# A change to a kernel

A Trainium2 kernel in raw Bass. Each change is traced through the code before it is run; then its result is given, and at the end why.

## The inputs

From the reference program:

~~~python
kernel_name = 'mk_seq_preln_d4_jaxref_r8_19bf1b'
~~~

The reference program's inputs, by name, type and shape:

~~~text
L0_attn_hidden_states: float32 [4, 1024, 128]
L0_attn_Wq: float32 [128, 128]
L0_attn_bq: float32 [128]
L0_attn_Wk: float32 [128, 128]
L0_attn_bk: float32 [128]
L0_attn_Wv: float32 [128, 128]
L0_attn_bv: float32 [128]
L0_attn_Wo: float32 [128, 128]
L0_attn_bo: float32 [128]
L0_ffn_gate_w: float32 [8, 128]
L0_ffn_w_up: float32 [8, 384, 128]
L0_ffn_w_down: float32 [8, 128, 192]
L0_ffn_sg_gate: float32 [192, 128]
L0_ffn_sg_up: float32 [192, 128]
L0_ffn_sg_down: float32 [128, 192]
L1_attn_w_qkv: float32 [384, 128]
L1_attn_w_o: float32 [128, 128]
L1_ffn_router_w: float32 [8, 128]
L1_ffn_W1: float32 [8, 128, 512]
L1_ffn_b1: float32 [8, 512]
L1_ffn_W2: float32 [8, 512, 128]
L1_ffn_b2: float32 [8, 128]
L2_attn_W_in: float32 [128, 512]
L2_attn_conv_w: float32 [256, 4]
L2_attn_conv_b: float32 [256]
L2_attn_W_x: float32 [256, 96]
L2_attn_W_dt: float32 [64, 256]
L2_attn_b_dt: float32 [256]
L2_attn_A_log: float32 [256, 16]
L2_attn_D: float32 [256]
L2_attn_W_out: float32 [256, 128]
L2_ffn_Wg: float32 [16, 128]
L2_ffn_W1: float32 [16, 128, 128]
L2_ffn_W2: float32 [16, 64, 128]
L2_ffn_Ws1: float32 [128, 256]
L2_ffn_Ws2: float32 [128, 128]
L3_attn_Win: float32 [128, 768]
L3_attn_conv_w: float32 [256, 4]
L3_attn_conv_b: float32 [256]
L3_attn_Wx: float32 [256, 192]
L3_attn_Wdt: float32 [64, 256]
L3_attn_bdt: float32 [256]
L3_attn_A_log: float32 [256, 128]
L3_attn_D: float32 [256]
L3_attn_ln_g: float32 [256]
L3_attn_ln_b: float32 [256]
L3_attn_Wout: float32 [256, 128]
L3_attn_res_scale: float32 [1]
L3_ffn_W_fc: float32 [512, 128]
L3_ffn_W_proj: float32 [128, 512]
~~~

## The kernel

This version passes the check below. Parts that the changes do not touch are left out, as marked.

~~~python
from contextlib import ExitStack
import numpy as np
import concourse.bass as bass
from concourse import mybir
from concourse.alu_op_type import AluOpType as ALU
ACT = mybir.ActivationFunctionType
F32 = mybir.dt.float32
BF16 = mybir.dt.bfloat16
AX = mybir.AxisListType
P = 128
BATCH, SEQ = 4, 1024
TOK = BATCH * SEQ
CH = 512
NCH = TOK // CH
# ... lines 15 to 25 left out
class Stage:
    def __init__(self, nc, name):
        self.nc, self.name, self.ctx, self.sems = nc, name, ExitStack(), []
# ... lines 29 to 31 left out
        for sem in self.sems:
            self.nc.sync.sem_clear(sem)
        self.ctx.close()
    def sb(self, name, shape, dt=F32):
        return self.ctx.enter_context(self.nc.sbuf_tensor(f"{self.name}_{name}", shape, dt))
    def ps(self, name, shape, dt=F32):
        return self.ctx.enter_context(self.nc.psum_tensor(f"{self.name}_{name}", shape, dt))
    def sem(self, name):
        self.sems.append(self.ctx.enter_context(self.nc.semaphore(f"{self.name}_{name}")))
        return self.sems[-1]
class Weights:
    def __init__(self, nc, g, name, items, at=0):
        self.here = g.ctx.enter_context(nc.semaphore(f"{name}_here"))
        self.tiles, self.moves = {}, []
        for key, shape, source in items:
            size = int(np.prod(shape[1:]))
            flat = g.area[0:shape[0], at:at + size]
            names = "abc"[:len(shape) - 1]
            sizes = dict(zip(names[1:], shape[2:]))
            self.tiles[key] = flat if len(shape) == 2 else flat.rearrange(f"p ({' '.join(names)}) -> p {' '.join(names)}", **sizes)
            self.moves.append((self.tiles[key], source))
            at += size
        self.end, self.all = at, 16 * len(items)
    def load(self, sp):
        for tile, source in self.moves:
            sp.dma_start(tile, source, allow_slow_non_contiguous=True).then_inc(self.here, 16)
def chunk(c):
# ... lines 59 to 66 stand in the diff
            self.sq, small = room
        else:
# ... lines 69 to 111 stand in the diff
    def scalar(self, act):
        def square(c):
# ... lines 114 to 120 stand in the diff
            act.activation(self.log[m][rows, :], self.var_ps[m][rows, :], ACT.Ln, bias=self.g.eps[rows, :]).then_inc(self.log_done, 1)
            act.wait_ge(self.log_done, m + 1)
            act.activation(self.inv[m][rows, :], self.log[m][rows, :], ACT.Exp, scale=-0.5).then_inc(self.inv_done, 1)
# ... lines 124 to 142 stand in the diff
        xin, over = s.sb("xin", [P, NT, P]), s.sb("over", [P, P])
        ps = s.ps("ps", [P, NCH, CH])
# ... lines 145 to 151 stand in the diff
            @block.sync
            def _(sp):
                sp.dma_start(g.ident[:, :], ident).then_inc(const_in, 16)
                for i in range(4):
# ... lines 156 to 159 left out
            def _(pool):
                pool.memset(g.eps[:, :], EPS).then_inc(ready, 1)
                pool.memset(g.ones[:, :], 1.0).then_inc(ready, 1)
                pool.memset(g.mean[:, :], 1.0 / P).then_inc(ready, 1)
                pool.memset(over[:, :], 1.0 / P).then_inc(ready, 1)
                pool.wait_ge(ready, 4)
                pool.wait_ge(const_in, 16)
                pool.tensor_tensor(g.centre[:, :], g.ident[:, :], over[:, :], ALU.subtract).then_inc(ready, 1)
                pool.tensor_copy(g.ident_b[:, :], g.ident[:, :]).then_inc(ready, 1)
                pool.wait_ge(ready, 6)
            @block.tensor
            def _(pe):
                pe.wait_ge(const_in, 16)
                pe.wait_ge(ready, 6)
                for t in range(NT):
                    if t % q == 0:
                        pe.wait_ge(x_in[t // q], 16)
                    mm = pe.transpose(ps[:, t // 4, (t % 4) * P:(t % 4 + 1) * P], xin[:, t, :], g.ident[:, :])
# ... lines 178 to 185 left out
            def _(act):
                act.wait_ge(ready, 6)
                norm.scalar(act)
            @block.vector
            def _(dve):
                for c in range(NCH):
                    dve.wait_ge(turned, c + 1)
                    dve.tensor_copy(g.xT[:, c * CH:(c + 1) * CH], ps[:, c, :]).then_inc(copied, 1)
                dve.wait_ge(copied, NCH)
                norm.vector(dve)
def pair_norm_stage(nc, g, name, tiles, gain):
    src = dst = tiles
    k = len(tiles)
    with Stage(nc, name) as s:
# ... lines 200 to 202 left out
        ps = s.ps("ps", [P, 8, CH])
        bank = lambda i: ps[:, i, :]
        mean_ps, var_ps = [bank(i) for i in range(3)], [bank(3), bank(4)]
        spread = [[bank(i) for i in (5, 6, 7, 0)], [bank(i) for i in (1, 2, 3, 4)]]
        w_ready, mean_ready, centred, squared = (s.sem(x) for x in ("w_ready", "mean_ready", "centred", "squared"))
        var_ready, log_done, inv_done, inv_spread, scaled, table = (
            s.sem(x) for x in ("var_ready", "log_done", "inv_done", "inv_spread", "scaled", "table"))
        cols = lambda c: slice(c * CH, (c + 1) * CH)
        group = lambda q: slice(32 * q, 32 * q + 32)
        with nc.Block() as block:
# ... lines 213 to 216 left out
            def _(pe):
                def mean(c):
                    if c >= 3:
                        pe.wait_ge(centred, k * (c - 2))
# ... lines 221 to 223 left out
                def variance(m):
                    pe.wait_ge(squared, 4 * k * (m + 1))
                    for i in range(k):
                        for q in range(4):
                            mm = pe.matmul(var_ps[m][group(q), :], mean_w[:, 0:32], sq[:, i, cols(4 * m + q)],
                                           start=i == 0, stop=i == k - 1)
                    mm.then_inc(var_ready, 1)
                def broadcast(m):
                    pe.wait_ge(inv_done, m + 1)
                    if m == 0:
                        pe.wait_ge(centred, k * 7)
                    else:
                        pe.wait_ge(centred, k * NCH)
                    for q in range(4):
                        mm = pe.matmul(spread[m][q], g.ident[group(q), 32 * q:32 * q + 1].to_broadcast([32, P]),
                                       inv[group(q), m, :], start=True, stop=True)
                    mm.then_inc(inv_spread, 1)
# ... lines 241 to 250 left out
            def _(dve):
                def scale(m):
                    dve.wait_ge(inv_spread, m + 1)
                    for q in range(4):
                        for i in range(k):
                            x = dst[i][:, cols(4 * m + q)]
                            dve.scalar_tensor_tensor(out=x, in0=x, scalar=gain.tiles["lg"][:, i:i + 1],
                                                     in1=spread[m][q], op0=ALU.mult, op1=ALU.mult).then_inc(scaled, 1)
                for c in range(NCH):
                    dve.wait_ge(mean_ready, c + 1)
                    for i in range(k):
                        dve.tensor_tensor(dst[i][:, cols(c)], src[i][:, cols(c)], mean_ps[c % 3], ALU.subtract).then_inc(centred, 1)
                dve.wait_ge(centred, k * NCH)
# ... lines 264 to 266 left out
                dve.wait_ge(scaled, k * NCH)
            @block.scalar
            def _(act):
                def square(c):
                    for i in range(k):
                        act.wait_ge(centred, k * c + i + 1)
                        act.activation(sq[:, i, cols(c)], dst[i][:, cols(c)], ACT.Square).then_inc(squared, 1)
                def inverse_root(m):
                    act.wait_ge(var_ready, m + 1)
                    act.activation(log[:, m, :], var_ps[m], ACT.Ln, bias=g.eps[:, :]).then_inc(log_done, 1)
                    act.wait_ge(log_done, m + 1)
                    act.activation(inv[:, m, :], log[:, m, :], ACT.Exp, scale=-0.5).then_inc(inv_done, 1)
# ... lines 279 to 286 left out
def store_stage(nc, g, out):
    with Stage(nc, "store") as s:
        y = s.sb("y", [P, NT, P])
        ps = s.ps("ps", [P, NCH, CH])
        turned, copied, stored = s.sem("turned"), s.sem("copied"), s.sem("stored")
# ... lines 292 to 318 left out
def qkv_stage(nc, g, name, w, vsb, stacks, tiles, stored, first_here, rope, ahead):
    qst, kst = tiles
    ITEMS = 2 * NCH
    with Stage(nc, name) as s:
# ... lines 323 to 327 left out
        ps, v_ps = s.ps("ps", [P, 6, CH]), s.ps("v", [P, 2, CH])
# ... lines 329 to 331 left out
        cols = lambda c: slice(c * CH, (c + 1) * CH)
# ... lines 333 to 335 left out
        with nc.Block() as block:
# ... lines 337 to 380 left out
            def _(pe):
# ... lines 382 to 390 left out
                for k in range(ITEMS):
# ... lines 392 to 395 left out
                    for r, n in enumerate((("wq", "wqr"), ("wk", "wkr"))[k % 2][:per]):
                        pe.matmul(bank(k, r), wt[n][:, :], g.xn[:, cols(k // 2)], start=True, stop=True).then_inc(prod, 1)
# ... lines 398 to 440 left out
            def _(act):
                def high(k):
# ... lines 443 to 448 left out
                    act.copy(hi(k), full[:, k % 4, :] if rope else bank(k, 0)).then_inc(hi_done, 1)
                def middle(k):
                    act.wait_ge(rest_done, k + 1)
                    act.copy(mid(k), rest[:, k % 4, :]).then_inc(mid_done, 1)
# ... lines 453 to 459 left out
def attention_stage(nc, g, name, vsb, stacks, tiles, stored, first_here, w, den, rden, scale, factor, after, blank):
    with Stage(nc, name) as s:
# ... lines 462 to 472 left out
        st = s.ps("st", [P, 3, CH])
        s1 = s.ps("s1", [P, 2, 2, CH])
        av = s.ps("av", [P, CH])
# ... lines 476 to 486 left out
        s1_moved, pool_step, moved_used = s.sem("s1_moved"), s.sem("pool_step"), s.sem("moved_used")
        LEVELS = 4
        moved = g.area[:, 4608:4608 + 2 * CH].rearrange("p (h t) -> p h t", t=CH)
# ... lines 490 to 496 stand in the diff
        own = lambda cut: cut - (cut > OFF)
        EARLY, LATE = (BATCH - 1) * PAIRS * 4, (NPAIR - 1) * 4
        by_chunk = rden.rearrange("(b h f) t -> b f h t", b=BATCH, f=2)
        cols = lambda c: slice(c * CH, (c + 1) * CH)
        with nc.Block() as block:
# ... lines 502 to 569 left out
            def _(sp):
# ... lines 571 to 579 left out
                def result(b, hp):
                    sp.wait_ge(evac, PAIRS * b + hp + 1)
                    for gr in range(4):
                        r = (2 * hp + gr // 2) * HD
                        sp.dma_start(g.xn[r:r + HD, chunk(2 * b + gr % 2)],
# ... lines 585 to 764 left out
            def _(dve):
# ... lines 766 to 812 left out
                def scale_ctx(c):
                    dve.wait_ge(inv_here[c], 16 if c < NCH - 2 else 48)
                    dve.tensor_tensor(g.xn[:, cols(c)], g.xn[:, cols(c)], rb[:, c, :], ALU.mult).then_inc(ctx_ready, 1)
                def add(c):
                    x, projected = g.xT[:, cols(c)], s1[:, c % 4 // 2, c % 2, :]
                    dve.wait_ge(proj_ready, c + 1)
                    if bo is None:
                        dve.scalar_tensor_tensor(out=x, in0=projected, scalar=factor, in1=x,
                                                 op0=ALU.mult, op1=ALU.add).then_inc(added, 1)
                    else:
                        dve.scalar_tensor_tensor(out=x, in0=projected, scalar=bo[:, :], in1=x,
                                                 op0=ALU.add, op1=ALU.add).then_inc(added, 1)
# ... lines 825 to 843 left out
                dve.wait_ge(added, NCH)
                norm.vector(dve)
def attention(nc, g, name, qkv, out, rope, scale, factor, ahead, after, blank=None):
# ... lines 847 to 849 left out
    stored = [g.ctx.enter_context(nc.semaphore(f"{name}_stored{u}")) for u in range(4)]
    first_here = g.ctx.enter_context(nc.semaphore(f"{name}_first_here"))
    with ExitStack() as kept:
        vsb = kept.enter_context(nc.sbuf_tensor(f"{name}_v", [P, NT, P], F32))
        tiles = [[kept.enter_context(nc.sbuf_tensor(f"{name}_{x}st{u}", [P, SEQ], BF16)) for u in range(4)] for x in "qk"]
# ... lines 855 to 866 left out
class Logits:
    def __init__(self, s, gate, e, banks=None):
        self.gate, self.e = gate, e
        self.gate32, self.rows = s.sb("gate32", [P, 32]), s.sb("gate_rows", [P, 2, CH])
        self.row_ps, self.tok_ps = banks or (s.ps("gate_row", [P, 2, CH]), s.ps("gate_tok", [P, 2, CH]))
        self.padded, self.rows_ready, self.rows_copied, self.logits = (
            s.sem(x) for x in ("padded", "rows_ready", "rows_copied", "logits"))
# ... lines 874 to 877 left out
    def multiply(self, pe, g, between=lambda: None):
        pe.wait_ge(self.padded, 2)
        for m in range(2):
            for q in range(4):
                c = 4 * m + q
                mm = pe.matmul(self.row_ps[32 * q:32 * q + 32, m, :], self.gate32[:, :], g.xn[:, c * CH:(c + 1) * CH],
# ... lines 884 to 891 left out
    def copy_rows(self, act):
        for m in range(2):
            act.wait_ge(self.rows_ready, m + 1)
            act.copy(self.rows[:, m, :], self.row_ps[:, m, :]).then_inc(self.rows_copied, 1)
# ... lines 896 to 903 left out
def mixture_stage(nc, g, name, route, w):
    E = 16
    wide, units = [P, NT, E], 8 * NCH
    with Stage(nc, name) as s:
# ... lines 908 to 912 left out
        held_g, held_u = s.sb("held_g", [P, NCH, CH]), s.sb("held_u", [P, NCH, CH])
        sg, h1, h = s.sb("sg", [P, 2, CH]), s.sb("h1", [P, 5, CH]), s.sb("h", [P, 4, CH])
        share, shared = s.sb("share", [P, 6, CH]), s.sb("shared", [P, 2, CH])
        ps = s.ps("ps", [P, 8, CH])
        gp, up, tps, yp = ps[:, 0:2, :], ps[:, 2:4, :], ps[:, 4:6, :], ps[:, 6:8, :]
# ... lines 918 to 921 left out
        comb_ready, turn_done, turn_copied = s.sem("comb_ready"), s.sem("turn_done"), [s.sem(f"turn_copied{i}") for i in range(2)]
        sent, share_in = [s.sem(f"sent{i}") for i in range(2)], [s.sem(f"share_in{u}") for u in range(6)]
        held_ready, held_done, shared_done = s.sem("held_ready"), s.sem("held_done"), s.sem("shared_done")
# ... lines 925 to 931 stand in the diff
                             turned[32 * j:32 * j + E, half, :].rearrange("r (c p) -> r c p", p=P)).then_inc(sent[half], 16)
        with nc.Block() as block:
            @block.sync
# ... lines 935 to 956 left out
            def _(pe):
                def hold(c):
                    if c >= 2:
                        pe.wait_ge(held_done, 2 * (c - 1))
                    pe.matmul(gp[:, c % 2, :], wg[:, 8, :], g.xn[:, cols(c)], start=True, stop=True)
                    pe.matmul(up[:, c % 2, :], wu[:, 8, :], g.xn[:, cols(c)], start=True, stop=True).then_inc(held_ready, 1)
                def widen(j):
# ... lines 964 to 968 left out
                    pe.matmul(gp[:, j % 2, :], wg[:, t, :], g.xn[:, cols(c)], start=True, stop=True).then_inc(g_ready, 1)
                    if j >= 2:
                        pe.wait_ge(h1_done, j - 1)
                    pe.matmul(up[:, j % 2, :], wu[:, t, :], g.xn[:, cols(c)], start=True, stop=True).then_inc(u_ready, 1)
# ... lines 973 to 1005 left out
            def _(dve):
# ... lines 1007 to 1011 left out
                def first(j):
                    c = j // 8
                    if j % 8 == 0:
# ... lines 1015 to 1017 left out
                        dve.tensor_tensor(shared[:, c % 2, :], held_g[:, c, :], held_u[:, c, :], ALU.mult).then_inc(shared_done, 1)
# ... lines 1019 to 1059 left out
            def _(act):
                def hold(c):
                    act.wait_ge(held_ready, c + 1)
                    act.activation(held_g[:, c, :], gp[:, c % 2, :], ACT.Silu).then_inc(held_done, 1)
                    act.copy(held_u[:, c, :], up[:, c % 2, :]).then_inc(held_done, 1)
# ... lines 1065 to 1091 left out
class Blank:
    PER = 3
    def __init__(self, nc, ctx, zero):
        self.zero = zero
        self.zeroed, self.cleared = (ctx.enter_context(nc.semaphore("f0_" + n)) for n in ("zeroed", "cleared"))
        self.sent = nc.dram_tensor("f0_sent", [PICK_SLOTS, PICK_WIDE], F32, kind="Internal").ap()
        self.by_row = self.sent.rearrange("(i p) d -> p i d", p=P)
        self.all = 16 * (PICK_SLOTS // P // self.PER)
# ... lines 1100 to 1105 left out
class Picked:
    def __init__(self, nc, ctx, blank):
        make = lambda n, shape, dt=F32: ctx.enter_context(nc.sbuf_tensor("f0_" + n, shape, dt))
        self.rows = make("rows", [P, 2 * NT * PICK_WIDE])
        self.slot = make("slot", [P, 2 * NT], mybir.dt.int32)
        self.ends, self.block_k = make("ends", [P, 8]), make("block_k", [P, PICK_BLOCKS])
        self.sent, self.blank = blank.sent, blank
        self.back = nc.dram_tensor("f0_back", [2 * TOK + PICK_SLOTS, P], F32, kind="Internal").ap()
def pick_stage(nc, g, name, w, picked):
    e, most = 8, TOK // PICK_BLOCK
    wide, both = [P, NT, e], [P, 2 * NT, e]
    n_rows = PICK_SLOTS // P
    with Stage(nc, name) as s:
# ... lines 1119 to 1131 left out
        step, turned, copied = (s.sem(x) for x in ("step", "turned", "copied"))
# ... lines 1133 to 1135 left out
        with nc.Block() as block:
# ... lines 1137 to 1149 left out
            def _(pe):
# ... lines 1151 to 1153 left out
                for t in range(NT):
                    if t % 4 == 0 and t >= 8:
                        pe.wait_ge(copied, 2 * (t // 4 - 1))
# ... lines 1157 to 1214 left out
            def _(act):
                found.copy_rows(act)
                def take(c):
                    act.wait_ge(turned, c + 1)
                    for r in range(2):
                        act.copy(rows[:, r, 4 * c:4 * c + 4, 0:P],
                                 tps[:, c % 2, :].rearrange("p (t d) -> p t d", d=P)).then_inc(copied, 1)
# ... lines 1222 to 1242 left out
def pick_glu_stage(nc, g, name, w, picked, ahead):
# ... lines 1244 to 1246 left out
    with Stage(nc, name) as s:
        own, shared = w.tiles["own"], w.tiles["shared"]
        xs = s.sb("xs", [P, 4, 3 * wide, PICK_WIDE])
        to, weight = s.sb("to", [P, n_rows], mybir.dt.int32), s.sb("weight", [P, n_rows])
# ... lines 1251 to 1257 left out
        xp, za, zb = s.ps("xp", [P, 2, CH]), s.ps("za", [P, 2, CH]), s.ps("zb", [P, 2, CH])
        rp = s.ps("rp", [P, 2, CH])
        kept = lambda x: g.ctx.enter_context(nc.semaphore(f"{name}_{x}"))
        scattered, r_sent = kept("scattered"), [kept(f"r_sent{u}") for u in range(3)]
        s_ready, s_silu, s_h, s_y, s_added = (s.sem(x) for x in ("s_ready", "s_silu", "s_h", "s_y", "s_added"))
        step, known, w_copied = s.sem("step"), s.sem("known"), s.sem("w_copied")
        x_here, tails_taken = [s.sem(f"x_here{i}") for i in range(4)], s.sem("tails_taken")
# ... lines 1265 to 1271 stand in the diff
        with nc.Block() as block:
            @block.gpsimd
            def _(pool):
                rows = picked.rows[:, :].rearrange("p (t d) -> p t d", d=PICK_WIDE)
# ... lines 1276 to 1301 left out
            def _(pe):
                def shared_up(c):
                    for t in range(2):
                        if c >= 1:
                            pe.wait_ge(s_h, 2 * (c - 1) + t + 1)
                        pe.matmul(za[:, t, :], shared[:, t, :], g.xn[:, cols(c)], start=True, stop=True)
                        pe.matmul(zb[:, t, :], shared[:, 2 + t, :], g.xn[:, cols(c)], start=True, stop=True).then_inc(s_ready, 1)
                def shared_down(c):
                    if c >= 2:
                        pe.wait_ge(s_added, c - 1)
                    for t in range(2):
                        pe.wait_ge(s_h, 2 * c + t + 1)
                        mm = pe.matmul(xp[:, c % 2, :], shared[:, 4 + t, :], h1[:, t, :], start=t == 0, stop=t == 1)
                    mm.then_inc(s_y, 1)
                def turn_x(i):
# ... lines 1317 to 1320 left out
                    for j in range(wide):
                        mm = pe.transpose(xp[:, i % 2, j * P:(j + 1) * P], xs[:, (i // 3) % 4, wide * (i % 3) + j, 0:P],
                                          g.ident[:, :])
                    mm.then_inc(x_turned, 1)
                def up(i):
# ... lines 1326 to 1330 left out
                    pe.matmul(za[:, i % 2, 0:PICK_BLOCK], wb[:, i % ring, 0:P], x, start=True, stop=True)
                    pe.matmul(za[:, i % 2, PICK_BLOCK:CH], wb[:, i % ring, 2 * P:3 * P], x, start=True, stop=True).then_inc(z_ready, 1)
                    pe.matmul(zb[:, i % 2, 0:PICK_BLOCK], wb[:, i % ring, P:2 * P], x, start=True, stop=True).then_inc(z_ready, 1)
                def down(i):
# ... lines 1335 to 1337 left out
                    for j in range(wide):
                        rows = rp[:, i % 2, j * P:(j + 1) * P]
# ... lines 1340 to 1358 left out
                banks = [za[:, 0, :], za[:, 1, :], zb[:, 0, :], zb[:, 1, :]]
                for c in range(NCH):
                    if c % 2 == 0:
                        pe.wait_ge(got_here[c // 2], 32)
                    if c >= 4:
                        pe.wait_ge(o_added, c - 3)
# ... lines 1365 to 1375 left out
            def _(act):
                for c in range(NCH):
                    for t in range(2):
# ... lines 1379 to 1381 left out
                        act.activation(sg1[:, t, :], za[:, t, :], ACT.Silu).then_inc(s_silu, 1)
                def take_weights(i):
# ... lines 1384 to 1386 left out
                    act.copy(wb[:, i % ring, :], own[:, bass.ds(first, per_expert)]).then_inc(w_copied, 1)
# ... lines 1388 to 1391 left out
                for i in range(PICK_BLOCKS):
# ... lines 1393 to 1395 left out
                    act.activation(sg1[:, i % 2, 0:PICK_BLOCK], za[:, i % 2, 0:PICK_BLOCK], ACT.Silu).then_inc(silu_done, 1)
                    act.activation(sg3[:, i % 2, :], za[0:64, i % 2, PICK_BLOCK:CH], ACT.Silu).then_inc(silu_done, 1)
# ... lines 1398 to 1401 left out
            def _(dve):
# ... lines 1403 to 1412 left out
                def shared_add(c):
                    dve.wait_ge(s_y, c + 1)
                    dve.tensor_tensor(g.xT[:, cols(c)], g.xT[:, cols(c)], xp[:, c % 2, :], ALU.add).then_inc(s_added, 1)
# ... lines 1416 to 1463 left out
                banks = [za[:, 0, :], za[:, 1, :], zb[:, 0, :], zb[:, 1, :]]
# ... lines 1465 to 1470 left out
BLOCK = 256
# ... lines 1472 to 1474 left out
class Routed:
    def __init__(self, nc, ctx):
        make = lambda n, shape, dt=F32: ctx.enter_context(nc.sbuf_tensor("f1_" + n, shape, dt))
        self.rows, self.slot = make("rows", [P, NT, WIDE]), make("slot", [P, NT], mybir.dt.int32)
        self.expert = make("expert", [P, BLOCKS], mybir.dt.int32)
        self.ends, self.block_k = make("ends", [P, 8]), make("block_k", [P, BLOCKS])
        self.b1, self.b2 = make("b1c", [P, BLOCKS, 4]), make("b2c", [P, BLOCKS])
        self.sent = nc.dram_tensor("f1_sent", [SLOTS, WIDE], F32, kind="Internal").ap()
        self.back = nc.dram_tensor("f1_back", [TOK + SLOTS, P], F32, kind="Internal").ap()
def top1_stage(nc, g, name, w, routed):
    e, bits = 8, 14
    wide = [P, NT, e]
    with Stage(nc, name) as s:
# ... lines 1488 to 1506 left out
        step, turned, copied = (s.sem(x) for x in ("step", "turned", "copied"))
# ... lines 1508 to 1513 left out
        with nc.Block() as block:
# ... lines 1515 to 1653 left out
            def _(act):
# ... lines 1655 to 1657 left out
                for c in range(NCH):
                    act.wait_ge(turned, c + 1)
                    act.copy(routed.rows[:, 4 * c:4 * c + 4, 0:P],
                             tps[:, c % 2, :].rearrange("p (t d) -> p t d", d=P)).then_inc(copied, 1)
def expert_stage(nc, g, name, w, routed, ahead):
    per, wide = 4, BLOCK // P
    groups = [range(i, min(i + 3, BLOCKS)) for i in range(0, BLOCKS, 3)]
    with Stage(nc, name) as s:
        w1, w2 = (w.tiles[x].rearrange("p t q -> p (t q)") for x in ("w1", "w2"))
        xs, to = s.sb("xs", [P, SLOTS // P, WIDE]), s.sb("to", [P, SLOTS // P], mybir.dt.int32)
# ... lines 1668 to 1675 left out
        xp, yr_ps = s.ps("xp", [P, 2, CH]), s.ps("yr_ps", [P, 2, CH])
        yp, rp = yr_ps[:, 0, 0:BLOCK], yr_ps[:, 1, 0:BLOCK]
        zp = s.ps("zp", [P, 4, CH])
        kept = lambda x: g.ctx.enter_context(nc.semaphore(f"{name}_{x}"))
        scattered, x_here = kept("scattered"), [s.sem(f"x_here{i}") for i in range(len(groups))]
        x_turned, x_copied = s.sem("x_turned"), s.sem("x_copied")
        z_ready, relu_done, y_ready, y_copied = (s.sem(x) for x in ("z_ready", "relu_done", "y_ready", "y_copied"))
        r_turned, r_copied = s.sem("r_turned"), s.sem("r_copied")
# ... lines 1684 to 1690 stand in the diff
        back = routed.back[0:TOK, :].rearrange("(t p) d -> p t d", p=P)
        at = lambda i: (slice((i % 2) * BLOCK, (i % 2 + 1) * BLOCK))
        with nc.Block() as block:
            @block.gpsimd
# ... lines 1695 to 1730 left out
            def _(pe):
                def turn_x(i):
# ... lines 1733 to 1736 left out
                    for j in range(wide):
                        mm = pe.transpose(xp[:, i % 2, j * P:(j + 1) * P], xs[:, wide * i + j, 0:P], g.ident[:, :])
                    mm.then_inc(x_turned, 1)
                def up(i):
# ... lines 1741 to 1744 left out
                    for t in range(per):
                        pe.matmul(zp[:, 2 * (i % 2) + t // 2, at(t)], wu[:, i % 4, t * P:(t + 1) * P], xt[:, i % 2, :],
# ... lines 1747 to 1756 left out
                def turn_y(i):
# ... lines 1758 to 1760 left out
                    for j in range(wide):
                        mm = pe.transpose(rp[:, j * P:(j + 1) * P], y[:, i % 2, j * P:(j + 1) * P], g.ident[:, :])
# ... lines 1763 to 1773 left out
                for c in range(NCH):
                    pe.wait_ge(got_here[c], 16)
                    if c >= 4:
                        pe.wait_ge(o_added, c - 3)
# ... lines 1778 to 1786 left out
            def _(act):
                def rows(i):
# ... lines 1789 to 1791 left out
                    act.copy(yr[:, i % 3, :, :], rp.rearrange("p (j d) -> p j d", d=P)).then_inc(r_copied, 1)
# ... lines 1793 to 1806 left out
            def _(dve):
# ... lines 1808 to 1829 left out
                def take_x(i):
# ... lines 1831 to 1833 left out
                    dve.tensor_copy(xt[:, i % 2, :], xp[:, i % 2, 0:BLOCK]).then_inc(x_copied, 1)
# ... lines 1835 to 1868 left out
        cols = lambda c: slice(c * CH, (c + 1) * CH)
# ... lines 1870 to 1950 left out
def mamba_dt_stage(nc, g, name, w, xs, dt, bcs, ahead):
    with Stage(nc, name) as s:
# ... lines 1953 to 1958 left out
        xp, vp = s.ps("xp", [96, 2, CH]), s.ps("vp", [P, 3, 2, CH])
# ... lines 1960 to 1965 left out
        cols = lambda c: slice(c * CH, (c + 1) * CH)
        sums_on_pool = lambda c: c % 2 == 0
        with nc.Block() as block:
# ... lines 1969 to 2003 left out
            def _(act):
                def take(c):
                    act.wait_ge(x_ready, c + 1)
                    act.copy(dtl[0:64, cols(c)], xp[0:64, c % 2, :]).then_inc(low_copied, 1)
                    act.copy(bcs[0:32, cols(c)], xp[64:96, c % 2, :]).then_inc(hi_done, 1)
# ... lines 2009 to 2036 left out
            def _(dve):
                for c in range(NCH):
                    dve.wait_ge(hi_done, c + 1)
                    st = lambda i: dve.wait_ge(bc_step, 4 * c + i)
                    if c >= 1:
                        st(0)
                    dve.tensor_tensor(rest[:, :], xp[64:96, c % 2, :], bcs[0:32, cols(c)], ALU.subtract).then_inc(bc_step, 1)
                    st(1)
                    dve.tensor_copy(mid[:, :], rest[:, :]).then_inc(bc_step, 1)
                    st(2)
# ... lines 2047 to 2065 left out
def mamba_scan_stage(nc, g, name, w, xs, dt, bcs, z_dram, ahead):
    with Stage(nc, name) as s:
# ... lines 2068 to 2074 left out
        hc = g.xn[:, :].rearrange("p (k t) -> p k t", t=SEQ)
        dtx, zb = s.sb("dtx", [P, 2, SEQ]), s.sb("zb", [P, 2, SEQ])
        bps, cps, yps = s.ps("bps", [P, 2, 2, CH]), s.ps("cps", [P, 2, CH]), s.ps("yps", [P, 2, CH])
        (sel_ready, a_exp, a_ready, b_ready, c_ready, c_copied, da_done, dtx_done, dbx_done, scan_done,
         hc_done, acc_done, y_used, gated, o_ready, added) = (s.sem(x) for x in (
             "sel_ready", "a_exp", "a_ready", "b_ready", "c_ready", "c_copied", "da_done", "dtx_done",
             "dbx_done", "scan_done", "hc_done", "acc_done", "y_used", "gated", "o_ready", "added"))
        z_in = [s.sem(f"z_in{u}") for u in range(2)]
        zs = z_dram.rearrange("(x p) t -> p x t", p=P)
        both = lambda ps: ps.rearrange("p f t -> p (f t)")
# ... lines 2085 to 2092 stand in the diff
                for weights in ahead:
                    weights.load(sp)
                for q in range(SEGS):
                    if q >= 2:
                        sp.wait_ge(gated, q - 1)
                    sp.dma_start(zb[:, q % 2, :], zs[:, q % 2, span(q)]).then_inc(z_in[q % 2], 16)
            @block.tensor
            def _(pe):
                def accumulate(k):
# ... lines 2102 to 2105 left out
                    for f in range(2):
                        mm = pe.matmul(yps[:, f, :], g.ident[:, :], hc[:, k % 4, f * CH:(f + 1) * CH],
                                       start=n == 0, stop=n == NS - 1)
                    mm.then_inc(acc_done, 1)
                def project(c):
                    pe.wait_ge(gated, 2 * (c // 2) + 2)
                    if c >= 6:
                        pe.wait_ge(added, c - 5)
# ... lines 2114 to 2119 left out
                for k in range(STEPS):
# ... lines 2121 to 2123 left out
                    for f in range(2):
                        mm = pe.matmul(bps[:, k % 2, f, :], sel[:, n:n + 1].to_broadcast([96, P]),
# ... lines 2126 to 2129 left out
                    for f in range(2):
                        mm = pe.matmul(cps[:, f, :], sel[:, NS + n:NS + n + 1].to_broadcast([96, P]),
# ... lines 2132 to 2152 left out
            def _(act):
# ... lines 2154 to 2158 left out
                for k in range(STEPS):
# ... lines 2160 to 2167 left out
                    act.copy(cb[:, k % 2, :], both(cps[:, :, :])).then_inc(c_copied, 1)
                norm.scalar(act)
            @block.vector
            def _(dve):
                def finish(q):
                    x = xs[:, q % 2, span(q)]
                    dve.wait_ge(acc_done, NS * (q + 1))
                    dve.scalar_tensor_tensor(out=x, in0=x, scalar=dcol[:, q % 2:q % 2 + 1], in1=both(yps[:, :, :]),
                                             op0=ALU.mult, op1=ALU.add).then_inc(y_used, 1)
                def add(c):
                    x = g.xT[:, c * CH:(c + 1) * CH]
                    dve.wait_ge(o_ready, c + 1)
                    dve.tensor_tensor(x, x, out_bank(c), ALU.add).then_inc(added, 1)
# ... lines 2181 to 2200 left out
                dve.wait_ge(added, NCH)
                norm.vector(dve)
            @block.gpsimd
            def _(pool):
                def gate(q):
# ... lines 2206 to 2208 left out
                    pool.tensor_tensor(y, y, zb[:, q % 2, :], ALU.mult).then_inc(gated, 1)
# ... lines 2210 to 2229 left out
def ssm_stage(nc, g, name, w, xs, gate):
    with Stage(nc, name) as s:
# ... lines 2232 to 2248 left out
        cols = lambda c: slice(c * CH, (c + 1) * CH)
        both = lambda t: t.rearrange("p f t -> p (f t)")
# ... lines 2251 to 2253 left out
        with nc.Block() as block:
# ... lines 2255 to 2335 left out
            def _(act):
                def c_copy(c):
                    act.wait_ge(c_ready, c + 1)
                    act.copy(cc[:, cols(c)], x3[:, c % 2, :]).then_inc(c_copied, 1)
# ... lines 2340 to 2345 left out
                act.copy(wxt[:, :, :].rearrange("p i d -> p (i d)"), x3[0:64, 0, 0:2 * P]).then_inc(wt_copied, 1)
                for m in range(2):
                    act.wait_ge(rows_ready, m + 1)
                    act.copy(rows[:, m, :], x0[:, m, :]).then_inc(rows_copied, 1)
# ... lines 2350 to 2431 left out
def ssm_out_stage(nc, g, name, w, yn, gate):
    with Stage(nc, name) as s:
        wout, lb, rs = (w.tiles[x] for x in ("wout", "lb", "rs"))
        yg = s.sb("yg", [P, 4, 2, CH])
# ... lines 2436 to 2442 stand in the diff
            def _(dve):
                def weigh(c):
                    if c >= 4:
# ... lines 2446 to 2449 left out
                def add(c):
                    dve.wait_ge(o_ready, c + 1)
                    x = g.xT[:, cols(c)]
                    dve.scalar_tensor_tensor(out=x, in0=ps[:, c % 4, :], scalar=rs[:, :], in1=x, op0=ALU.mult,
                                             op1=ALU.add).then_inc(added, 1)
# ... lines 2455 to 2461 left out
                dve.wait_ge(added, NCH)
# ... lines 2463 to 2467 left out
            def _(pe):
                pe.wait_ge(w.here, w.all)
                for c in range(NCH):
                    if c >= 4:
                        pe.wait_ge(added, c - 3)
                    for i in range(2):
                        pe.wait_ge(gated, 2 * c + i + 1)
                        mm = pe.matmul(ps[:, c % 4, :], wout[:, i, :], yg[:, c % 4, i, :], start=i == 0, stop=i == 1)
# ... lines 2476 to 2481 left out
def spike_stage(nc, g, name, w):
# ... lines 2483 to 2486 left out
    with Stage(nc, name) as s:
# ... lines 2488 to 2491 left out
        zp, yp, cp = s.ps("zp", [P, 3, CH]), s.ps("yp", [P, 2, CH]), s.ps("cp", [P, 2, CH])
        z_ready, relu_done, h_done = (s.sem(x) for x in ("z_ready", "relu_done", "h_done"))
        y_ready, y_copied, stepped, added = (s.sem(x) for x in ("y_ready", "y_copied", "stepped", "added"))
# ... lines 2495 to 2497 left out
        with nc.Block() as block:
            @block.tensor
            def _(pe):
# ... lines 2501 to 2508 left out
                def count(c):
                    pe.wait_ge(spiked, c + 1)
                    if c >= 2:
                        pe.wait_ge(added, c - 1)
# ... lines 2513 to 2517 left out
                for j, (c, t) in enumerate(units):
                    if j >= 3:
                        pe.wait_ge(relu_done, j - 2)
                    pe.matmul(zp[:, j % 3, 0:wide[c]], wfc[:, t, :], g.xn[:, spans[c]], start=True, stop=True).then_inc(z_ready, 1)
# ... lines 2522 to 2529 left out
            def _(act):
                for j, (c, t) in enumerate(units):
                    act.wait_ge(z_ready, j + 1)
                    act.activation(r[:, j % 2, 0:wide[c]], zp[:, j % 3, 0:wide[c]], ACT.Relu).then_inc(relu_done, 1)
                    act.wait_ge(relu_done, j + 1)
                    act.activation(h[:, j % 3, 0:wide[c]], r[:, j % 2, 0:wide[c]], ACT.Square).then_inc(h_done, 1)
                    if t == tiles - 1:
# ... lines 2537 to 2539 left out
                        act.copy(y[:, c % 3, 0:wide[c]], yp[:, c % 2, 0:wide[c]]).then_inc(y_copied, 1)
            @block.vector
            def _(dve):
                def add(c):
                    x = g.xT[:, spans[c]]
                    dve.wait_ge(counted, c + 1)
                    dve.scalar_tensor_tensor(out=x, in0=cp[:, c % 2, 0:wide[c]], scalar=1.0 / steps, in1=x, op0=ALU.mult,
                                             op1=ALU.add).then_inc(added, 1)
# ... lines 2548 to 2572 left out
                dve.wait_ge(added, n_spans)
def build(nc, a, out):
    with ExitStack() as ctx:
# ... lines 2576 to 2578 left out
        g.xT, g.xn = buffer("xT", [P, TOK]), buffer("xn", [P, TOK])
# ... lines 2580 to 2602 left out
            gate0.tiles["before"] = g.area[:, gate0.end:gate0.end + P]
            gate0.moves.append((gate0.tiles["before"], a["f1_before"]))
# ... lines 2605 to 2643 left out
        with nc.sbuf_tensor("m3_xs", [P, 2, TOK], F32) as xs, nc.sbuf_tensor("m3_gate", [P, 2, TOK], F32) as gate:
# ... lines 2645 to 2745 left out
~~~

## The check

Each version is built for the chip and then run in the instruction-level simulator with its race detector on. The run must end, and the outputs must be finite and agree with the reference within bounds. A version can fail by a data race, a semaphore race, a deadlock, NaN or inf, wrong values, a read of memory that it has not written, or a refusal by the build. The simulator fills memory that was never written with NaN and refuses most reads of bytes that still belong to an earlier tile.

## Change 1, to the kernel above

~~~diff
--- before.py
+++ after.py
@@ -59,8 +59,8 @@
     return bass.ds(c * CH, CH)
 class Norm:
     GROUPS = (range(0, 3), range(3, 6), range(6, NCH))
-    def __init__(self, s, g, banks, ready, room=None):
-        self.g, self.ready = g, ready
+    def __init__(self, s, g, banks, ready, room=None, by_dve=()):
+        self.g, self.ready, self.by_dve = g, ready, by_dve
         if room is None:
             room = s.sb("norm", [P, TOK + 6 * CH])
         if isinstance(room, list):
@@ -69,43 +69,49 @@
             self.sq, small = room[:, 0:TOK], room[:, TOK:TOK + 6 * CH]
         self.log = [small[:, m * CH:(m + 1) * CH] for m in range(3)]
         self.inv = [small[:, (3 + m) * CH:(4 + m) * CH] for m in range(3)]
-        self.centre_ps, self.var_ps = banks[0:3], [banks[3], banks[4], banks[0]]
-        self.spread_ps = [[banks[i] for i in group] for group in ((5, 6, 7), (2, 3, 4), (1, 5))]
-        self.centred, self.squared, self.copied, self.var_ready, self.log_done, self.inv_done, self.inv_spread, self.scaled = (
-            s.sem("norm_" + x) for x in ("centred", "squared", "copied", "var_ready", "log_done", "inv_done", "inv_spread", "scaled"))
+        self.centre_ps, self.var_ps = banks[0:3], [banks[3], banks[4], banks[3]]
+        self.spread_ps = [banks[5:8], banks[5:8], [banks[4], banks[2]]]
+        self.centred, self.squared, self.act_copied, self.dve_copied, self.var_ready, self.log_done, self.inv_done, self.inv_spread, self.scaled = (
+            s.sem("norm_" + x) for x in ("centred", "squared", "act_copied", "dve_copied", "var_ready", "log_done", "inv_done",
+                                         "inv_spread", "scaled"))
     def cols(self, c):
         return slice(c * CH, (c + 1) * CH)
+    def wait_copied(self, engine, c):
+        if c in self.by_dve:
+            engine.wait_ge(self.dve_copied, sum(i in self.by_dve for i in range(c + 1)))
+        else:
+            engine.wait_ge(self.act_copied, sum(i not in self.by_dve for i in range(c + 1)))
     def centre(self, pe, c):
         pe.wait_ge(self.ready, c + 1)
         if c >= 3:
-            pe.wait_ge(self.copied, c - 2)
+            self.wait_copied(pe, c - 3)
         pe.matmul(self.centre_ps[c % 3], self.g.centre[:, :], self.g.xT[:, self.cols(c)], start=True, stop=True).then_inc(self.centred, 1)
         if c == 3:
             self.variance(pe, 0)
         if c == 6:
-            self.variance(pe, 1)
+            self.spread(pe, 0)
     def variance(self, pe, m):
         chunks = self.GROUPS[m]
         pe.wait_ge(self.squared, chunks[-1] + 1)
         if m == 2:
-            pe.wait_ge(self.copied, 7)
+            pe.wait_ge(self.log_done, 1)
         for q, c in enumerate(chunks):
             mm = pe.matmul(self.var_ps[m][32 * q:32 * q + 32, :], self.g.mean[:, :], self.sq[:, self.cols(c)], start=True, stop=True)
         mm.then_inc(self.var_ready, 1)
     def spread(self, pe, m):
         pe.wait_ge(self.inv_done, m + 1)
         if m == 1:
-            pe.wait_ge(self.copied, 6)
+            pe.wait_ge(self.scaled, 3)
         if m == 2:
-            pe.wait_ge(self.copied, NCH)
-            pe.wait_ge(self.scaled, 1)
+            pe.wait_ge(self.log_done, 2)
+            self.wait_copied(pe, 5)
         for q in range(len(self.GROUPS[m])):
             group = slice(32 * q, 32 * q + 32)
             mm = pe.matmul(self.spread_ps[m][q], self.g.ident[group, 32 * q:32 * q + 1].to_broadcast([32, P]),
                            self.inv[m][group, :], start=True, stop=True)
         mm.then_inc(self.inv_spread, 1)
     def finish(self, pe):
-        self.spread(pe, 0)
+        self.variance(pe, 1)
         self.variance(pe, 2)
         self.spread(pe, 1)
         self.spread(pe, 2)
@@ -114,7 +120,7 @@
             act.wait_ge(self.centred, c + 1)
             act.activation(self.sq[:, self.cols(c)], self.centre_ps[c % 3], ACT.Square).then_inc(self.squared, 1)
         def copy(c):
-            act.copy(self.g.xn[:, self.cols(c)], self.centre_ps[c % 3]).then_inc(self.copied, 1)
+            act.copy(self.g.xn[:, self.cols(c)], self.centre_ps[c % 3]).then_inc(self.act_copied, 1)
         def inverse_root(m):
             rows = slice(0, 32 * len(self.GROUPS[m]))
             act.wait_ge(self.var_ready, m + 1)
@@ -124,19 +130,27 @@
         act.preload_act_table_set("natural_log_exp_and_others")
         for c in range(NCH):
             square(c)
-            copy(c)
+            if c < 6 and c not in self.by_dve:
+                copy(c)
             if c == 3:
                 inverse_root(0)
-            if c == 6:
-                inverse_root(1)
+        inverse_root(1)
         inverse_root(2)
     def vector(self, dve):
+        for c in self.by_dve:
+            dve.wait_ge(self.centred, c + 1)
+            dve.tensor_copy(self.g.xn[:, self.cols(c)], self.centre_ps[c % 3]).then_inc(self.dve_copied, 1)
         for m, chunks in enumerate(self.GROUPS):
-            dve.wait_ge(self.copied, chunks[-1] + 1)
+            if m < 2:
+                self.wait_copied(dve, chunks[-1])
+                if self.by_dve:
+                    self.wait_copied(dve, self.by_dve[-1])
+            else:
+                dve.wait_ge(self.squared, NCH)
             dve.wait_ge(self.inv_spread, m + 1)
             for q, c in enumerate(chunks):
                 x = self.g.xn[:, self.cols(c)]
-                dve.tensor_tensor(x, x, self.spread_ps[m][q], ALU.mult).then_inc(self.scaled, 1)
+                dve.tensor_tensor(x, x if m < 2 else self.centre_ps[c % 3], self.spread_ps[m][q], ALU.mult).then_inc(self.scaled, 1)
         dve.wait_ge(self.scaled, NCH)
 def load_stage(nc, g, x, ident, ahead):
     with Stage(nc, "load") as s:
@@ -145,7 +159,7 @@
         const_in, x_in = s.sem("const_in"), [s.sem(f"x_in{i}") for i in range(4)]
         turned, copied = s.sem("turned"), s.sem("copied")
         ready = s.sem("ready")
-        norm = Norm(s, g, [ps[:, c, :] for c in range(NCH)], copied)
+        norm = Norm(s, g, [ps[:, c, :] for c in (0, 1, 2, 3, 7, 4, 5, 6)], copied)
         src = x.rearrange("b (t p) d -> p (b t) d", p=P)
         q = NT // 4
         with nc.Block() as block:
@@ -490,7 +504,7 @@
         den_in, inverted, inv_out = s.sem("den_in"), s.sem("inverted"), s.sem("inv_out")
         inv_here = [s.sem(f"inv_here{c}") for c in range(NCH)]
         ctx_ready, proj_ready, added = s.sem("ctx_ready"), s.sem("proj_ready"), s.sem("added")
-        norm = Norm(s, g, [st[:, i, :] for i in range(3)] + [av[:, :]] + [s1[:, i // 2, i % 2, :] for i in range(4)], added,
+        norm = Norm(s, g, [st[:, i, :] for i in range(3)] + [av[:, :]] + [s1[:, i // 2, i % 2, :] for i in (3, 0, 1, 2)], added,
                     pt[:, :, :].rearrange("p k t -> p (k t)"))
         UNITS, CUTS, LEAD, OFF = 32, 16, 10, 3
         OWN = CUTS - 1
@@ -925,7 +939,8 @@
         g_ready, u_ready, silu_done = s.sem("g_ready"), s.sem("u_ready"), s.sem("silu_done")
         h1_done, h_done, y_ready, y_added = (s.sem(x) for x in ("h1_done", "h_done", "y_ready", "y_added"))
         norm = Norm(s, g, [ps[:, i, :] for i in range(8)], y_added, [held_g[:, :, :].rearrange("p c t -> p (c t)"),
-                                                                    held_u[:, 0:6, :].rearrange("p c t -> p (c t)")])
+                                                                    held_u[:, 0:6, :].rearrange("p c t -> p (c t)")],
+                    range(6))
         cols = lambda c: slice(c * CH, (c + 1) * CH)
         def send(engine, half, j):
             engine.dma_start(by_group[j, :, 4 * half:4 * half + 4, :],
@@ -1265,7 +1280,7 @@
         x_turned, x_copied, z_ready, silu_done = (s.sem(x) for x in ("x_turned", "x_copied", "z_ready", "silu_done"))
         h_done, y_ready, r_copied, padded = s.sem("h_done"), s.sem("y_ready"), s.sem("r_copied"), s.sem("padded")
         got_here, o_turned, o_added = [s.sem(f"got_here{c}") for c in range(NCH // 2)], s.sem("o_turned"), s.sem("o_added")
-        norm = Norm(s, g, [xp[:, 0, :], xp[:, 1, :], rp[:, 0, :], rp[:, 1, :], za[:, 0, :], za[:, 1, :], zb[:, 0, :], zb[:, 1, :]], o_added)
+        norm = Norm(s, g, [xp[:, 0, :], xp[:, 1, :], rp[:, 0, :], rp[:, 1, :], zb[:, 1, :], za[:, 0, :], za[:, 1, :], zb[:, 0, :]], o_added)
         sent = picked.sent.rearrange("(i p) d -> p i d", p=P)
         back = picked.back[0:2 * TOK, :].rearrange("(r t p) d -> p r t d", r=2, p=P)
         cols = lambda c: slice(c * CH, (c + 1) * CH)
@@ -1684,7 +1699,7 @@
         to_ready, r_sent = s.sem("to_ready"), [kept(f"r_sent{u}") for u in range(3)]
         got_here = [s.sem(f"got_here{c}") for c in range(NCH)]
         o_turned, o_added = s.sem("o_turned"), s.sem("o_added")
-        norm = Norm(s, g, [xp[:, 0, :], xp[:, 1, :], yr_ps[:, 0, :], yr_ps[:, 1, :]] + [zp[:, i, :] for i in range(4)], o_added,
+        norm = Norm(s, g, [xp[:, 0, :], xp[:, 1, :], yr_ps[:, 0, :], yr_ps[:, 1, :]] + [zp[:, i, :] for i in (3, 0, 1, 2)], o_added,
                     [routed.rows[:, :, :].rearrange("p t d -> p (t d)")[:, 0:TOK],
                      xs[:, :, :].rearrange("p i d -> p (i d)")[:, 0:6 * CH]])
         sent = routed.sent.rearrange("(i p) d -> p i d", p=P)
@@ -2085,8 +2100,8 @@
         span = lambda q: slice(q // 2 * SEQ, (q // 2 + 1) * SEQ)
         out_bank = lambda c: cps[:, c % 2, :] if c < 2 or c >= 6 else bps[:, (c - 2) // 2, c % 2, :]
         room = [da[:, :, :].rearrange("p k t -> p (k t)"), hs[:, :, :].rearrange("p k t -> p (k t)")]
-        norm = Norm(s, g, [yps[:, 0, :], yps[:, 1, :], bps[:, 0, 0, :], bps[:, 0, 1, :], bps[:, 1, 0, :], bps[:, 1, 1, :],
-                           cps[:, 0, :], cps[:, 1, :]], added, room)
+        norm = Norm(s, g, [yps[:, 0, :], yps[:, 1, :], bps[:, 0, 0, :], bps[:, 0, 1, :], aux[:, 1, :], bps[:, 1, 0, :],
+                           bps[:, 1, 1, :], aux[:, 0, :]], added, room, range(2, 6))
         with nc.Block() as block:
             @block.sync
             def _(sp):
@@ -2436,7 +2451,7 @@
         ps = s.ps("ps", [P, 4, CH])
         gated, o_ready, added = (s.sem(x) for x in ("gated", "o_ready", "added"))
         norm_ps = s.ps("norm_ps", [P, 4, CH])
-        norm = Norm(s, g, [norm_ps[:, i, :] for i in range(4)] + [ps[:, i, :] for i in range(4)], added)
+        norm = Norm(s, g, [norm_ps[:, i, :] for i in range(4)] + [ps[:, i, :] for i in (3, 0, 1, 2)], added)
         cols = lambda c: slice(c * CH, (c + 1) * CH)
         with nc.Block() as block:
             @block.vector
~~~

### Trace

1. Hunks in order.
   - `Norm.__init__`: new `by_dve`; `var_ps` becomes banks 3, 4, 3; `spread_ps` becomes 5-7, 5-7 and [4, 2]; `copied` splits into `act_copied` and `dve_copied`.
   - `wait_copied` is new; `centre`, `variance`, `spread` and `finish` get other waits and another order.
   - `scalar`: ACT copies only chunks below 6 that are not in `by_dve`; `inverse_root(1)` moves after the loop.
   - `vector`: DVE copies the `by_dve` chunks from `centre_ps` to `g.xn`; group 2 multiplies `centre_ps` by `spread_ps` directly.
   - Load, attention, pick_glu, expert and ssm_out permute banks.
   - Mixture passes `range(6)`; mamba_scan changes banks to use `aux` and passes `range(2, 6)`.

2. PE order with the default `by_dve=()`. centre 0, 1, 2, 3, variance(0), centre 4, 5, 6, spread(0), centre 7, then variance(1), variance(2), spread(1), spread(2).
   ACT order: square and copy for 0 to 3, inverse_root(0), square and copy for 4 and 5, square 6, square 7, inverse_root(1), inverse_root(2).
   Is there a cycle? variance(0) needs `squared` 3. centre(6) needs chunk 3 copied, and ACT reaches that before inverse_root(0). spread(0) needs `inv_done` 1, which rests on variance(0), already issued. centre(7) needs chunk 4 copied, so `act_copied` 5. variance(1) needs 6 squares and variance(2) needs 8. No cycle inside Norm in the default case.

3. `act_copied` counts. Waiting for chunk c asks for c+1 increments when `by_dve` is empty. Six copies occur in all, and the largest request is chunk 5, value 6. For mamba's `range(2, 6)`, ACT makes 2 increments (chunks 0, 1) and DVE makes 4; waiting for chunk 5 asks `dve_copied` 4. For mixture, DVE makes 6. Counts are reachable.

4. Bank reuse in the shared part. variance(2) overwrites bank 3 after `log_done` 1, and the Ln of group 0 was its reader. spread(1) overwrites 5-7 after `scaled` 3, the three multiplies of group 0. spread(2) takes bank 4 after `log_done` 2, and bank 2 (chunk 5) after chunk 5 is copied; its square is covered by variance(1)'s `squared` 6. Chunks 6 and 7 stay in banks 0 and 1, which nothing printed overwrites inside Norm. These close.

5. Load: list (0, 1, 2, 3, 7, 4, 5, 6). variance(0) writes `ps[3]` after centre(3) waited for `copied` 4. spread(0) writes `ps[4..6]` after centre(6) waited for `copied` 7. variance(1) writes `ps[7]` after centre(7) waited for 8. The transposed data has been taken each time.

6. Group 2 on DVE: `dve.tensor_tensor(x, x if m < 2 else self.centre_ps[c % 3], self.spread_ps[m][q], ALU.mult)`. For c = 6, in0 is bank 0 and in1 is bank 4; for c = 7, banks 1 and 2. Both tensor inputs are in PSUM. Is that legal? The Trainium skill, on its PSUM page, says that a VectorE instruction may take at most one tensor input from PSUM, and that a second one is read as zeros with no error reported. On the chip chunks 6 and 7 would come out zero in every norm. Whether this builder refuses it or the simulator models the zeros is not settled by the printed lines. This is a serious fault, shared by all Norm users.

7. Reuse of `centre_ps` under `by_dve`. Before the change, centre(c) waited for `copied` c-2. That copy followed `square(c)` on ACT, a strict FIFO, so the one wait covered both readers of the bank. Does `wait_copied` still cover the square?
   With an ACT copy, yes. With a DVE copy it waits only on `dve_copied`, raised by
   `dve.wait_ge(self.centred, c + 1)` and `dve.tensor_copy(...).then_inc(self.dve_copied, 1)`.
   DVE waits for PE alone there, not for `squared`.

8. Mixture, `range(6)`, first trip with reuse. centre(0) writes bank 0 and raises `centred` to 1. Both `square(0)` on ACT and copy 0 on DVE become free. centre(3) targets bank 0 and waits for `ready` 4 and `dve_copied` 1. No PE wait on `squared` precedes it: variance(0), with `squared` 3, is issued after centre(3)'s matmul. So PE may overwrite bank 0 while ACT's `square(0)` reads it.
   Does `y_added` order it? That semaphore concerns the accumulated `xT`; `square(0)` itself waits only on `centred` 1, and no printed increment tells PE that it ended.

9. Later trips. centre(4) and (5) overwrite banks 1 and 2 after variance(0)'s `squared` 3, covering squares 1 and 2. centre(6) overwrites bank 0, holding chunk 3, after `dve_copied` 4; `square(3)` needs `squared` 4, while PE knows only 3. spread(0) then waits for `inv_done` 1, which ACT raises after square(3), but that is after the write. centre(7) overwrites bank 1, holding chunk 4, after `dve_copied` 5; `square(4)` lies after inverse_root(0) on ACT, and nothing tells PE about it. Three open pairs.

10. Mamba, `range(2, 6)`. centre(3) and (4) wait for `act_copied` 1 and 2, covering squares 0 and 1. centre(5) waits for `dve_copied` 1, with square 2 covered by `squared` 3. centre(6) and (7) wait for `dve_copied` 2 and 3, leaving `square(3)` and `square(4)` open as in step 9.

11. The same pairs read together: ACT's square and DVE's copy of chunk c leave the same wait, `centred` c+1, and read the same bank and all quadrants. The skill's PSUM page counts two engines reading one bank and quadrant as a collision, reads against reads included. Group 2 has `dve.wait_ge(self.squared, NCH)`, which keeps DVE behind the squares; the early copies have no such line.

12. Interleaving: in mamba `norm.vector(dve)` stands after `dve.wait_ge(added, NCH)`, so DVE copies start only after all 8 adds. If PE issued centre(5) before project(7), PE would stall for ever. The PE call sites are left out, so this stays undecided. No printed line defines `aux` in mamba either.

13. Weighing: step 8 gives an access pair that no semaphore orders on any schedule, a PE write against an ACT read of the same bank, and steps 9 to 11 add more. The two-PSUM-input multiply threatens a build refusal or wrong values, but the printed lines do not show a check for it. A race report would arise during the run, ahead of any comparison of outputs. The forecast is a data race over `centre_ps`, with a refusal or wrong values from step 6 as the alternatives.

Verdict before the run: it fails with a data race (chance of passing: 6 in 100).

### Result

The version was refused by the build.

~~~text
AssertionError: tensor_tensor: in0 and in1 cannot both be in PSUM; an instruction reads at most one non-scalar input from PSUM (copy one to SBUF first)
  line 2640, in build: load_stage(nc, g, a["x"], a["ident"], (qkv0,))
  line 203, in load_stage: @block.vector
  line 209, in _: norm.vector(dve)
  line 153, in vector: dve.tensor_tensor(x, x if m < 2 else self.centre_ps[c % 3], self.spread_ps[m][q], ALU.mult).then_inc(self.scaled, 1)
~~~

## Trying a fix

Step 6 found it: at line 153, reached first from `load_stage`, group 2 gives in0 `centre_ps` and in1 `spread_ps`, both PSUM. Chunks 6 and 7 need SBUF copies, which ACT's `copy` supplies. Steps 7 to 11 need DVE copies behind squares; mamba's `aux` likely means `cps`.

~~~diff
--- before.py
+++ after.py
@@ -131,5 +131,5 @@
         for c in range(NCH):
             square(c)
-            if c < 6 and c not in self.by_dve:
+            if c not in self.by_dve:
                 copy(c)
             if c == 3:
@@ -139,17 +139,14 @@
     def vector(self, dve):
         for c in self.by_dve:
-            dve.wait_ge(self.centred, c + 1)
+            dve.wait_ge(self.squared, c + 1)
             dve.tensor_copy(self.g.xn[:, self.cols(c)], self.centre_ps[c % 3]).then_inc(self.dve_copied, 1)
         for m, chunks in enumerate(self.GROUPS):
-            if m < 2:
-                self.wait_copied(dve, chunks[-1])
-                if self.by_dve:
-                    self.wait_copied(dve, self.by_dve[-1])
-            else:
-                dve.wait_ge(self.squared, NCH)
+            self.wait_copied(dve, chunks[-1])
+            if self.by_dve:
+                self.wait_copied(dve, self.by_dve[-1])
             dve.wait_ge(self.inv_spread, m + 1)
             for q, c in enumerate(chunks):
                 x = self.g.xn[:, self.cols(c)]
-                dve.tensor_tensor(x, x if m < 2 else self.centre_ps[c % 3], self.spread_ps[m][q], ALU.mult).then_inc(self.scaled, 1)
+                dve.tensor_tensor(x, x, self.spread_ps[m][q], ALU.mult).then_inc(self.scaled, 1)
         dve.wait_ge(self.scaled, NCH)
 def load_stage(nc, g, x, ident, ahead):
@@ -2101,6 +2098,6 @@
         out_bank = lambda c: cps[:, c % 2, :] if c < 2 or c >= 6 else bps[:, (c - 2) // 2, c % 2, :]
         room = [da[:, :, :].rearrange("p k t -> p (k t)"), hs[:, :, :].rearrange("p k t -> p (k t)")]
-        norm = Norm(s, g, [yps[:, 0, :], yps[:, 1, :], bps[:, 0, 0, :], bps[:, 0, 1, :], aux[:, 1, :], bps[:, 1, 0, :],
-                           bps[:, 1, 1, :], aux[:, 0, :]], added, room, range(2, 6))
+        norm = Norm(s, g, [yps[:, 0, :], yps[:, 1, :], bps[:, 0, 0, :], bps[:, 0, 1, :], cps[:, 1, :], bps[:, 1, 0, :],
+                           bps[:, 1, 1, :], cps[:, 0, :]], added, room, range(2, 6))
         with nc.Block() as block:
             @block.sync
~~~

Every multiply now takes one PSUM input. The final `act_copied` requests are 8 by default, 2 in mixture and 4 in mamba, all reached. Each DVE copy follows its square, so `dve_copied` covers both readers and adds no cycle inside `Norm`. The eight banks of `bps`, `cps` and `yps` serve mamba. The main risk is a deadlock or a bank still in use at PE call sites that are left out. Chance of passing: 77 in 100.

The patched version passed the check.

The pass confirms that one PSUM input per multiply is accepted and that the counts are met; the patched version was not run on a chip. The patch cures the refusal but gives up direct reads for group 2, since ACT copies chunks 6 and 7 again. Copying `spread_ps` to SBUF instead would also have satisfied the assertion. No run tested the `squared` wait alone, and replacing `aux` guessed at left-out lines.

## Why change 1 failed

The rule comes from the message, and the Trainium skill's PSUM page states the same limit: a VectorE instruction takes at most one tensor input from PSUM. The assertion needs only the operands' memories, so no timing or semaphore value matters. Before change 1 the line read `dve.tensor_tensor(x, x, ...)`, and ACT's `copy(c)` had put every chunk into `g.xn`.

On a chip. The build refuses this version, so no program exists and nothing reaches a chip.

The trace in hindsight. Step 6 found the line, the banks and the rule, then left open whether the builder refuses it. Step 13 ranked the race first because "A race report would arise during the run, ahead of any comparison of outputs". That compared the race with wrong values only. A refusal comes before any run, depends on no schedule, and the stated check lists a refusal by the build among its failures.

The printed calls also set the two faults apart: `load_stage` passes no `by_dve`, so the race of steps 7 to 10 does not exist there, while the illegal multiply does.

That race, in mixture and mamba, was not run. Its reasoning holds on the printed waits: `dve_copied` did not imply `squared`. The patched version has neither it nor the paired reads of step 11, because each DVE copy starts with `dve.wait_ge(self.squared, c + 1)`.

The passing run rules out the stall of step 12: the patched version still gives mamba `range(2, 6)`, leaves `centre` and the PE code alone, and its run ended. The question about `aux` stayed open, since the patched version uses `cps` banks there instead.

To carry over. When a change lets a VectorE two-tensor operation read a matmul result directly instead of its SBUF copy, check where the other tensor input lives: two PSUM inputs are refused at build, ahead of any race that the same change opens.
